# A change to a kernel

A Trainium2 kernel in raw Bass. Each change is traced through the code before it is run; then its result is given, and at the end why.

## The inputs

From the reference program:

~~~python
kernel_name = 'mk_conv_seq_d2_conv_nchw512_2d7994'
~~~

The reference program's inputs, by name, type and shape:

~~~text
x: float32 [8, 512, 32, 32]
L0_conv_gn_w: float32 [512]
L0_conv_gn_b: float32 [512]
L0_conv_qkv_w: float32 [1536, 512]
L0_conv_out_w: float32 [512, 512]
L0_conv_out_b: float32 [512]
L1_conv_gn_scale: float32 [512]
L1_conv_gn_bias: float32 [512]
L1_conv_wq: float32 [512, 512]
L1_conv_bq: float32 [512]
L1_conv_wk: float32 [512, 512]
L1_conv_bk: float32 [512]
L1_conv_wv: float32 [512, 512]
L1_conv_bv: float32 [512]
L1_conv_wp: float32 [512, 512]
L1_conv_bp: float32 [512]
~~~

## The kernel

This version passes the check below. Parts that the changes do not touch are left out, as marked.

~~~python
from contextlib import ExitStack
import concourse.bass as bass
from concourse import mybir
ALU = mybir.AluOpType
ACT = mybir.ActivationFunctionType
F32 = mybir.dt.float32
F32R = mybir.dt.float32r
AX_X = mybir.AxisListType.X
P = 128
B, C, N = 8, 512, 1024
KT = C // P
JT = N // P
HEADS, HD = 8, 64
PAIRS = HEADS // 2
QU = 256
TILES = QU // P
UNITS = N // QU
HALF = 512
TURNS = JT // 2
PROBS = 4
SCALE = float(C) ** -0.5
EPS0, EPS1 = 1e-5, 1e-6
GROUPS = 32
V_GNW, V_GNB, V_OB, V_GS, V_GB, V_BQ, V_BK, V_BV, V_BP = range(9)
W_QK, W_V, W_O, W_Q1, W_K1, W_P1, W_V1 = 0, 8, 12, 16, 20, 24, 28
CHUNKS = W_Q1
def f(ap):
    return ap.bitcast(F32)
def wait(eng, sem, value):
    if isinstance(value, int) and value <= 0:
        return
    eng.wait_ge(sem, value)
def wait_apart(eng, sem, value, passed):
    eng.wait_ge(sem, value)
    eng.sem_inc(passed, 1)
class Slots:
    def __init__(self, pre, items, act_kinds, dve_kinds, whole=None):
        self.pre, self.items = pre, items
        self.act_kinds, self.dve_kinds = act_kinds, dve_kinds
        self.pos = {it: n for n, it in enumerate(items)}
        self.act = self.running(items, act_kinds)
        self.dve = self.running(items, dve_kinds)
        self.pre_act = self.running(pre, act_kinds)
        self.pre_dve = self.running(pre, dve_kinds)
        w = whole or self
        self.per_full, self.per_act, self.per_dve = len(w.items), w.act[-1], w.dve[-1]
    @staticmethod
    def running(items, kinds):
        counts = [0]
        for it in items:
            counts.append(counts[-1] + (it[0] in kinds))
        return counts
    def slot(self, it):
        return self.pos[it] % 2
    def full(self, b, it):
        return b * self.per_full + (len(self.pre) + self.pos[it] + 1)
    def act_done(self, b, it):
        return b * self.per_act + (self.pre_act[-1] + self.act[self.pos[it] + 1])
    def dve_done(self, b, it):
        return b * self.per_dve + (self.pre_dve[-1] + self.dve[self.pos[it] + 1])
    def act_before(self, b):
        return b * self.per_act + self.pre_act[-1]
    def dve_before(self, b):
        return b * self.per_dve + self.pre_dve[-1]
# ... lines 65 to 79 left out
def over_batches(eng, body):
    body(0, False)
    with eng.Fori(1, B - 1, 1) as b:
        body(b, False)
    body(B - 1, True)
def split_weights(nc, x, w_in, v_in, t_in, scratch, w_m_dram, vecs, tables, b2, norm, n_hi, n_lo):
    with ExitStack() as ctx:
        def sb(name, shape, dt=F32):
            return ctx.enter_context(nc.sbuf_tensor(name, shape, dt))
        def sem(name):
            return ctx.enter_context(nc.semaphore(name))
# ... lines 91 to 97 left out
        prod = ctx.enter_context(nc.psum_tensor("w_prod", [P, KT, HALF], F32))
        bias = ctx.enter_context(nc.psum_tensor("w_bias", [P, HALF], F32))
        group = ctx.enter_context(nc.psum_tensor("first_group", [P, 2, HALF], F32))
# ... lines 101 to 111 left out
            def load(g):
                sp.dma_start(raw[:, g % 2], w_in[:, 4 * g:4 * g + 4, :]).then_inc(loaded[g % 2], 16)
            def store(g):
                sp.wait_ge(lo_done, g + 1)
                sp.dma_start(scratch[:, 4 * g:4 * g + 4], f(both[:, g % 2])).then_inc(stored[g % 2], 16)
# ... lines 117 to 135 left out
            def hi(g):
                act.wait_ge(loaded[g % 2], 16 * (g // 2 + 1))
                if g >= 2:
                    act.wait_ge(stored[g % 2], 16 * (g // 2))
                nc.scalar.activation(both[:, g % 2, :, 0, :], raw[:, g % 2], ACT.Copy).then_inc(hi_done, 1)
# ... lines 141 to 150 left out
            def lo(g):
                dve.wait_ge(hi_done, g + 1)
                nc.vector.tensor_tensor(both[:, g % 2, :, 1, :], raw[:, g % 2], f(both[:, g % 2, :, 0, :]),
                                        ALU.subtract).then_inc(lo_done, 1)
# ... lines 155 to 188 left out
        def _(pool):
            pool.wait_ge(small_in, 32)
            norm.power(pool, group_read, 2)
            for ct in range(KT):
                norm.tile_lo(pool, 0, ct, first_x[:, ct], n_hi[:, ct], n_lo[:, ct])
class Norm:
    CHAIN = 6
# ... lines 196 to 216 left out
    def half_stats(self, ct, k, x):
        self.nc.vector.bn_stats(self.stats[:, ct, k, :], x[:, k * HALF:(k + 1) * HALF]).then_inc(self.halves, 1)
    def join_halves(self, dve, n, ct):
        v = self.nc.vector
        wait_apart(dve, self.halves, n * (2 * KT) + (2 * ct + 2), self.passed)
        v.bn_aggr(self.mv[:, ct, :], self.stats[:, ct].rearrange("p a b -> p (a b)")).then_inc(self.tiles, 1)
    def tile_stats(self, dve, n, ct, x):
        for k in range(2):
            self.half_stats(ct, k, x)
        self.join_halves(dve, n, ct)
    def mean_matmul(self, pe, n, out):
        pe.wait_ge(self.tiles, n * KT + KT)
        return self.nc.tensor.matmul(out, self.averager, self.mv[:, :, 0], start=True, stop=True)
    def after_means(self, dve, n, psum, released, released_count):
        v = self.nc.vector
        v.tensor_copy(self.gmean[:], psum).then_inc(released, 1)
        dve.wait_ge(released, released_count)
        dve.wait_ge(self.tiles, n * KT + KT)
        v.tensor_tensor(self.dev[:], self.mv[:, :, 0], self.gmean[:], ALU.subtract).then_inc(self.chain, 1)
        dve.wait_ge(self.chain, n * self.CHAIN + 1)
        v.tensor_tensor(self.var[:], self.dev[:], self.dev[:], ALU.mult).then_inc(self.chain, 1)
        dve.wait_ge(self.chain, n * self.CHAIN + 2)
        v.tensor_tensor(self.var[:], self.var[:], self.mv[:, :, 1], ALU.add).then_inc(self.chain, 1)
    def var_matmul(self, pe, n, out):
        pe.wait_ge(self.chain, n * self.CHAIN + 3)
        return self.nc.tensor.matmul(out, self.averager, self.var[:], start=True, stop=True)
    def after_vars(self, second, psum, released):
        self.nc.vector.tensor_scalar(self.vareps[:], psum, self.affine[second][2], None, ALU.add).then_inc(released, 1)
    def power(self, pool, released, released_count):
        pool.wait_ge(released, released_count)
        self.nc.gpsimd.tensor_tensor(self.rstd[:], self.vareps[:], self.minus_half, ALU.pow
                                     ).then_inc(self.rstd_ready, 1)
    def coefficients(self, dve, n, second):
        v = self.nc.vector
        weight, shift, _ = self.affine[second]
        dve.wait_ge(self.rstd_ready, n + 1)
        v.tensor_tensor(self.a[:], self.rstd[:], weight, ALU.mult).then_inc(self.chain, 1)
        dve.wait_ge(self.chain, n * self.CHAIN + 4)
        v.tensor_tensor(self.ma[:], self.gmean[:], self.a[:], ALU.mult).then_inc(self.chain, 1)
        dve.wait_ge(self.chain, n * self.CHAIN + 5)
        v.tensor_tensor(self.b[:], shift, self.ma[:], ALU.subtract).then_inc(self.chain, 1)
    def tile_hi(self, act, n, ct, x, out):
        act.wait_ge(self.chain, n * self.CHAIN + 6)
        self.nc.scalar.activation(out, x, ACT.Identity, bias=self.b[:, ct:ct + 1],
                                  scale=self.a[:, ct:ct + 1]).then_inc(self.hi_done, 1)
    def tile_mid(self, dve, n, ct, x):
        dve.wait_ge(self.chain, n * self.CHAIN + 6)
        dve.wait_ge(self.hi_done, n * KT + (ct + 1))
        self.nc.vector.tensor_scalar(x, x, self.a[:, ct:ct + 1], self.b[:, ct:ct + 1], ALU.mult, ALU.add
                                     ).then_inc(self.mid_done, 1)
    def tile_lo(self, pool, n, ct, x, hi, out):
        pool.wait_ge(self.mid_done, n * KT + (ct + 1))
        self.nc.gpsimd.tensor_tensor(out, x, f(hi), ALU.subtract).then_inc(self.lo_done, 1)
def three(nc, out, w_hi, w_lo, m_hi, m_lo, first, last):
    nc.tensor.matmul(out, w_hi, m_hi, start=first, stop=False)
    nc.tensor.matmul(out, w_hi, m_lo, start=False, stop=False)
    return nc.tensor.matmul(out, w_lo, m_hi, start=False, stop=last)
def attend_heads(nc, x, x1, scratch, vecs, ident, norm, n_hi, n_lo):
    with ExitStack() as ctx:
        def sb(name, shape, dt=F32):
            return ctx.enter_context(nc.sbuf_tensor(name, shape, dt))
        def sem(name):
            return ctx.enter_context(nc.semaphore(name))
        U = HEADS * UNITS
        TILES_KEPT = 6
        LAG = 2
        BEHIND = 3
# ... lines 284 to 286 left out
        q_st = sb("q_st", [P, 2, N], F32R)
        k_hi = sb("k_hi", [P, 2, N], F32R)
        k_lo = sb("k_lo", [P, 2, N], F32R)
        probs = sb("probs", [P, TILES_KEPT, N])
        pt_hi = sb("pt_hi", [P, TURNS, 2, QU], F32R)
        pt_lo = sb("pt_lo", [P, TURNS, 2, QU], F32R)
        side = sb("side", [P, 2, QU])
        o_mid = sb("o_mid", [P, 2, N])
        o_hi = sb("o_hi", [P, PAIRS, N], F32R)
        o_lo = sb("o_lo", [P, PAIRS, N], F32R)
        x_in = sb("x_in", [P, 2, N])
        neg_max = sb("neg_max", [P, TILES_KEPT])
        total = sb("total", [P, TILES_KEPT])
        inverse = sb("inverse", [P, TILES_KEPT])
        slot = ctx.enter_context(nc.psum_tensor("slot", [P, 2, 2 * HALF], F32))
        turn = ctx.enter_context(nc.psum_tensor("turn", [P, 2, 2, QU], F32))
        mix = ctx.enter_context(nc.psum_tensor("mix", [P, 2, HALF], F32))
        x_loaded = [sem("x_loaded0"), sem("x_loaded1")]
        qk_loaded = [sem("wqk_loaded0"), sem("wqk_loaded1")]
        v_loaded = [sem(f"wv_loaded{i}") for i in range(4)]
        o_loaded = [sem(f"wo_loaded{i}") for i in range(4)]
        r_loaded = [sem(f"residual_loaded{i}") for i in range(KT)]
        y_stored = [sem(f"y_stored{i}") for i in range(KT)]
        scale_passed = sem("scale_passed")
        zeroed = sem("zeroed")
        slot_full = sem("slot_full")
        act_released = sem("act_released")
        dve_released = sem("dve_released")
        q_hi_ready = sem("q_hi_ready")
        k_hi_twice = sem("k_hi_twice")
        max_ready = sem("max_ready")
        inverse_ready = sem("inverse_ready")
        probs_ready = sem("probs_ready")
        turn_full = sem("turn_full")
        turn_hi = sem("turn_hi")
        turn_lo = sem("turn_lo")
        mixed = sem("mixed")
        side_ready = sem("side_ready")
        mix_added = sem("mix_added")
        pair_hi = sem("pair_hi")
        pair_lo = sem("pair_lo")
        STATS_AT, MEANS_AT, VARS_AT, COEF_AT, NORM_AT = 4, 22, 24, 25, 27
        def projected_at(s):
            if s >= U:
                return HEADS, s - U
            if s % 2 == 0 and s // UNITS + 1 < HEADS:
                return s // UNITS + 1, (s % UNITS) // 2
            return None
        def order(last):
            items = []
            for s in range(U):
                items.append(("S", s, 0))
                if projected_at(s):
                    items.append(("QK",) + projected_at(s))
                items.append(("S", s, 1))
                if s < LAG:
                    items += [("V", 2 * s), ("V", 2 * s + 1)]
                if s in (MEANS_AT, VARS_AT):
                    items.append(("GN", s))
            if not last:
                items += [("QK", HEADS, 0), ("QK", HEADS, 1)]
            return items + [("OUT", m) for m in range(KT)]
        pre = [("QK", 0, 0), ("QK", 0, 1)]
        ring = Slots(pre, order(False), ("V", "QK", "S"), ("V", "QK", "GN", "OUT"))
        ring_last = Slots(pre, order(True), ring.act_kinds, ring.dve_kinds, ring)
        def x_count(b, k):
            return b * (8 * 2 * KT) + 16 * (k // 2 + 1)
        def x1_tile(m):
            return (4, 5, 2, 3)[m]
        block = ctx.enter_context(nc.Block())
        @block.sync
        def _(sp):
            def load_x(b, last, i):
                if last:
                    sp.wait_ge(y_stored[i], 16)
                source = x1[0] if last else x[b + 1]
                sp.dma_start(x_in[:, i % 2], source[i * P:(i + 1) * P, :]).then_inc(x_loaded[i % 2], 16)
            def load_qk(h):
                sp.dma_start(f(w_qk[:, h % 2].rearrange("p a k m -> p (a k m)")),
                             scratch[:, W_QK + h % HEADS].rearrange("p a n -> p (a n)")).then_inc(qk_loaded[h % 2], 16)
            def load_vo(c, chunk, loaded):
                sp.dma_start(f(w_vo[:, c]), scratch[:, chunk + c]).then_inc(loaded[c], 16)
            for c in range(2):
# ... lines 370 to 372 left out
            def body(b, last):
                r = ring_last if last else ring
                def store(m):
                    sp.wait_ge(dve_released, r.dve_done(b, ("OUT", m)))
                    sp.dma_start(x1[b, m * P:(m + 1) * P, :], probs[:, x1_tile(m), :]).then_inc(y_stored[m], 16)
# ... lines 378 to 407 left out
                for m in range(KT):
                    if not last:
                        sp.wait_ge(slot_full, r.full(b, ("OUT", m)))
                        load_vo(m, W_V, v_loaded)
# ... lines 412 to 418 left out
        def _(pe):
# ... lines 420 to 437 left out
            def body(b, last):
                r = ring_last if last else ring
                def project_v(i):
                    r.wait_free(pe, act_released, dve_released, b, ("V", i))
                    for kt in range(KT):
                        if i == 0:
                            pe.wait_ge(v_loaded[kt], b * 16 + 16)
                        for jj in range(2):
                            js = slice((2 * i + jj) * P, (2 * i + jj + 1) * P)
                            mm = three(nc, slot[:, r.slot(("V", i)), jj * HALF:(jj + 1) * HALF],
                                       n_hi[:, kt, js], n_lo[:, kt, js],
                                       w_vo[:, kt, 0, :], w_vo[:, kt, 1, :], kt == 0, kt == KT - 1)
                    mm.then_inc(slot_full, 1)
# ... lines 451 to 469 left out
                def turn_item(u, a):
                    if a == 0:
                        pe.wait_ge(probs_ready, b * (TILES * U) + TILES * (u + 1))
                    wait(pe, turn_lo, b * (TURNS * U) + (TURNS * u + a - 1))
                    for jj in range(2):
                        for t in range(TILES):
                            mm = nc.tensor.transpose(turn[:, a % 2, jj, t * P:(t + 1) * P],
                                                     probs[:, (TILES * u + t) % TILES_KEPT,
                                                           (2 * a + jj) * P:(2 * a + jj + 1) * P], ident)
                    mm.then_inc(turn_full, 1)
                def mix_item(k):
# ... lines 481 to 484 left out
                    if a == 0:
                        wait(pe, mix_added, b * U + (u - 1))
                    for n, part in enumerate((pt_hi, pt_lo)):
                        for jj in range(2):
                            mm = nc.tensor.matmul(mix[:, u % 2, 0:QU], vt[:, 2 * a + jj, u // UNITS, :], part[:, a, jj, :],
                                                  start=(n == 0 and a + jj == 0),
                                                  stop=(n == 1 and a == TURNS - 1 and jj == 1))
# ... lines 492 to 506 left out
                def group_stats(s, product):
                    r.wait_free(pe, act_released, dve_released, b, ("GN", s))
                    product(pe, b + 1, slot[:, r.slot(("GN", s)), 0:KT]).then_inc(slot_full, 1)
                for s in range(U + LAG):
                    part = projected_at(s)
                    for a in range(TURNS):
                        if s >= LAG:
# ... lines 514 to 517 left out
                        if s >= U:
                            if not last:
                                project_qk(r, b, *part, [a])
                        elif a == 0 or a == (3 if part else 2):
                            scores(s, int(a > 0))
                        elif part and a < 3:
                            project_qk(r, b, *part, [2 * a - 2, 2 * a - 1])
                    if s < LAG:
                        project_v(2 * s)
                        project_v(2 * s + 1)
                    if s == MEANS_AT:
                        group_stats(s, norm.mean_matmul)
                    if s == VARS_AT:
                        group_stats(s, norm.var_matmul)
                for k in range(TURNS * U - BEHIND, TURNS * U):
# ... lines 533 to 541 left out
        def _(act):
            def qk_hi(r, b, h, half):
                at = r.slot(("QK", h, half)) if h else half
                act.wait_ge(slot_full, r.full(b, ("QK", h, half)) if h else 1 + half)
                cols = slice(half * HALF, (half + 1) * HALF)
                nc.scalar.activation(q_st[0:HD, h % 2, cols], slot[0:HD, at, 0:HALF], ACT.Copy, scale=SCALE
                                     ).then_inc(q_hi_ready, 1)
                nc.scalar.activation(k_hi[HD:P, h % 2, cols], slot[HD:P, at, 0:HALF], ACT.Copy).then_inc(act_released, 1)
            def k_hi_again(r, b, h, half):
                cols = slice(half * HALF, (half + 1) * HALF)
                act.wait_ge(act_released, r.act_done(b, ("QK", h, half)) if h else 1 + half)
                nc.scalar.activation(k_hi[0:HD, h % 2, cols], f(k_hi[HD:P, h % 2, cols]), ACT.Copy).then_inc(k_hi_twice, 1)
            for half in range(2):
                qk_hi(ring, 0, 0, half)
                k_hi_again(ring, 0, 0, half)
            def body(b, last):
                r = ring_last if last else ring
                def v_hi(i):
                    act.wait_ge(slot_full, r.full(b, ("V", i)))
                    for jj in range(2):
                        src = slot[:, r.slot(("V", i)), jj * HALF:(jj + 1) * HALF].rearrange("p (g e d) -> p g e d", g=PAIRS, e=2)
                        dst = vt[:, 2 * i + jj].rearrange("p (g e) (w d) -> p g (e w) d", e=2, w=2)[:, :, 0:4:3]
                        done = nc.scalar.activation(dst, src, ACT.Copy)
                    done.then_inc(act_released, 1)
                def exponentials(u, t):
                    i = TILES * u + t
                    act.wait_ge(max_ready, b * (TILES * U) + (i + 1))
                    wait(act, turn_full, b * (TURNS * U) + TURNS * (u - 2))
                    k = i % TILES_KEPT
                    for m in range(KT):
                        if i == x1_tile(m):
                            wait(act, y_stored[m], b * 16)
                    nc.scalar.activation(probs[:, k, :], slot[:, r.slot(("S", u, t)), :], ACT.Exp,
                                         bias=neg_max[:, k:k + 1], accum_out=total[:, k:k + 1]).then_inc(act_released, 1)
                def turn_his(u, a):
                    act.wait_ge(turn_full, b * (TURNS * U) + (TURNS * u + a + 1))
                    wait(act, mixed, b * (TURNS * U) + (TURNS * (u - 1) + a + 1))
                    nc.scalar.activation(pt_hi[:, a], turn[:, a % 2], ACT.Copy).then_inc(turn_hi, 1)
                def sides(u):
                    odd = (u // UNITS) % 2
                    to, frm = (slice(HD, P), slice(0, HD)) if odd else (slice(0, HD), slice(HD, P))
                    act.wait_ge(mixed, b * (TURNS * U) + TURNS * (u + 1))
                    wait(act, mix_added, b * U + (u - 1))
                    nc.scalar.activation(side[to, u % 2, :], mix[frm, u % 2, 0:QU], ACT.Copy).then_inc(side_ready, 1)
                def pair_his(u):
                    g = u // (2 * UNITS)
                    act.wait_ge(mix_added, b * U + (u + 1))
                    nc.scalar.activation(o_hi[:, g, :], o_mid[:, g % 2], ACT.Copy).then_inc(pair_hi, 1)
                for s in range(U + LAG + 2):
                    turned = LAG <= s < U + LAG
                    part = projected_at(s) if s < U + (0 if last else LAG) else None
                    if turned:
                        turn_his(s - LAG, 0)
                    if LAG < s <= U:
                        exponentials(s - 1, 1)
                    if turned:
                        turn_his(s - LAG, 1)
                    if s < U and part:
                        exponentials(s, 0)
                    if turned:
                        turn_his(s - LAG, 2)
                    if 0 <= s - LAG - 1 < U:
                        sides(s - LAG - 1)
                    if s < U and not part:
                        exponentials(s, 0)
                    if turned and s >= U:
                        turn_his(s - LAG, 3)
                    if part:
                        qk_hi(r, b, *part)
                    if turned and s < U:
                        turn_his(s - LAG, 3)
                    if part:
                        k_hi_again(r, b, *part)
                    if s < LAG:
                        exponentials(s, 1)
                        v_hi(2 * s)
                        v_hi(2 * s + 1)
                    if s >= LAG + 1 and (s - LAG - 1) % (2 * UNITS) == 2 * UNITS - 1:
                        pair_his(s - LAG - 1)
                    if NORM_AT <= s < NORM_AT + KT:
                        ct = s - NORM_AT
                        act.wait_ge(x_loaded[ct % 2], x_count(b, KT + ct))
                        norm.tile_hi(act, b + 1, ct, x_in[:, ct % 2], n_hi[:, ct])
            over_batches(act, body)
        @block.vector
        def _(dve):
            nc.vector.memset(f(k_lo[HD:P, :, :]), 0.0).then_inc(zeroed, 1)
            def qk_lo(r, b, h, half):
                at = r.slot(("QK", h, half)) if h else half
                dve.wait_ge(q_hi_ready, b * (2 * HEADS) + (2 * h + half + 1))
                s = slot[:, at, 0:HALF]
                cols = slice(half * HALF, (half + 1) * HALF)
                nc.vector.scalar_tensor_tensor(q_st[HD:P, h % 2, cols], s[0:HD], SCALE, f(q_st[0:HD, h % 2, cols]),
                                               ALU.mult, ALU.subtract)
                dve.wait_ge(act_released, r.act_done(b, ("QK", h, half)) if h else 1 + half)
                nc.vector.tensor_tensor(k_lo[0:HD, h % 2, cols], s[HD:P], f(k_hi[HD:P, h % 2, cols]), ALU.subtract
                                        ).then_inc(dve_released, 1)
            for half in range(2):
                qk_lo(ring, 0, 0, half)
            def body(b, last):
                r = ring_last if last else ring
                def v_lo(i):
                    dve.wait_ge(act_released, r.act_done(b, ("V", i)))
                    for jj in range(2):
                        src = slot[:, r.slot(("V", i)), jj * HALF:(jj + 1) * HALF].rearrange("p (g e d) -> p g e d", g=PAIRS, e=2)
                        heads = vt[:, 2 * i + jj].rearrange("p (g e) (w d) -> p g (e w) d", e=2, w=2)
                        done = nc.vector.tensor_tensor(heads[:, :, 1:3], src, f(heads[:, :, 0:4:3]), ALU.subtract)
                    done.then_inc(dve_released, 1)
                def maxima(u, t):
                    k = (TILES * u + t) % TILES_KEPT
                    dve.wait_ge(slot_full, r.full(b, ("S", u, t)))
                    nc.vector.tensor_reduce(neg_max[:, k:k + 1], slot[:, r.slot(("S", u, t)), :], AX_X, ALU.max,
                                            negate=True).then_inc(max_ready, 1)
                def inverses(u, t):
                    k = (TILES * u + t) % TILES_KEPT
                    dve.wait_ge(act_released, r.act_done(b, ("S", u, t)))
                    nc.vector.reciprocal(inverse[:, k:k + 1], total[:, k:k + 1]).then_inc(inverse_ready, 1)
                def turn_los(u, a):
                    dve.wait_ge(turn_hi, b * (TURNS * U) + (TURNS * u + a + 1))
                    nc.vector.tensor_tensor(pt_lo[:, a], turn[:, a % 2], f(pt_hi[:, a]), ALU.subtract).then_inc(turn_lo, 1)
                def add_sides(u):
                    own = slice(HD, P) if (u // UNITS) % 2 else slice(0, HD)
                    at = (u % UNITS) * QU
                    dve.wait_ge(side_ready, b * U + (u + 1))
                    g = u // (2 * UNITS)
                    if u % (2 * UNITS) == 0:
                        wait(dve, pair_lo, b * PAIRS + (g - 1))
                    nc.vector.tensor_tensor(o_mid[own, g % 2, at:at + QU], mix[own, u % 2, 0:QU], side[own, u % 2, :], ALU.add
                                            ).then_inc(mix_added, 1)
                def residual(m):
                    dve.wait_ge(slot_full, r.full(b, ("OUT", m)))
                    dve.wait_ge(r_loaded[m], b * 16 + 16)
                    y = probs[:, x1_tile(m), :]
                    nc.vector.scalar_tensor_tensor(y, slot[:, r.slot(("OUT", m)), :], vecs[:, V_OB, m:m + 1], y,
                                                   ALU.add, ALU.add).then_inc(dve_released, 1)
                for s in range(U + LAG + 2):
                    turned = LAG <= s < U + LAG
                    part = projected_at(s) if s < U + (0 if last else LAG) else None
                    if turned:
                        turn_los(s - LAG, 0)
                    if LAG < s <= U:
                        inverses(s - 1, 1)
                    if s < U:
                        maxima(s, 0)
                    if turned:
                        turn_los(s - LAG, 1)
                        if s < U and part:
                            inverses(s, 0)
                        turn_los(s - LAG, 2)
                    if 0 <= s - LAG - 1 < U:
                        add_sides(s - LAG - 1)
                    if s < U and not (part and turned):
                        inverses(s, 0)
                    if LAG <= s < U and not part:
                        maxima(s, 1)
                    if turned and s >= U:
                        turn_los(s - LAG, 3)
                    if part:
                        qk_lo(r, b, *part)
                    if turned and s < U:
                        turn_los(s - LAG, 3)
                    if LAG <= s < U and part:
                        maxima(s, 1)
                    if s < LAG:
                        maxima(s, 1)
                        inverses(s, 1)
                        v_lo(2 * s)
                        v_lo(2 * s + 1)
                    if STATS_AT <= s <= STATS_AT + 4 * KT and s % 2 == 0:
                        ct, k = (s - STATS_AT) // 4, (s - STATS_AT) // 2 % 2
                        if k == 0 and ct > 0:
                            norm.join_halves(dve, b + 1, ct - 1)
                        if ct < KT:
                            dve.wait_ge(x_loaded[ct % 2], x_count(b, ct))
                            norm.half_stats(ct, k, x_in[:, ct % 2])
                    if s == MEANS_AT:
                        dve.wait_ge(slot_full, r.full(b, ("GN", s)))
                        norm.after_means(dve, b + 1, slot[:, r.slot(("GN", s)), 0:KT], dve_released,
                                         r.dve_done(b, ("GN", s)))
                    if s == VARS_AT:
                        dve.wait_ge(slot_full, r.full(b, ("GN", s)))
                        norm.after_vars(int(last), slot[:, r.slot(("GN", s)), 0:KT], dve_released)
                    if s == COEF_AT:
                        norm.coefficients(dve, b + 1, int(last))
                    if NORM_AT <= s < NORM_AT + KT:
                        norm.tile_mid(dve, b + 1, s - NORM_AT, x_in[:, (s - NORM_AT) % 2])
                for m in range(KT):
                    residual(m)
            over_batches(dve, body)
        @block.gpsimd
        def _(pool):
            def body(b, last):
                r = ring_last if last else ring
                def normalise(u, t):
                    k = (TILES * u + t) % TILES_KEPT
                    wait_apart(pool, inverse_ready, b * (TILES * U) + (TILES * u + t + 1), scale_passed)
                    nc.gpsimd.tensor_scalar(probs[:, k, :], probs[:, k, :], inverse[:, k:k + 1], 1.0,
                                            ALU.mult, ALU.mult).then_inc(probs_ready, 1)
                def pair_los(u):
                    g = u // (2 * UNITS)
                    pool.wait_ge(pair_hi, b * PAIRS + (g + 1))
                    nc.gpsimd.tensor_tensor(o_lo[:, g, :], o_mid[:, g % 2], f(o_hi[:, g, :]), ALU.subtract
                                            ).then_inc(pair_lo, 1)
                for s in range(U + LAG + 2):
# ... lines 746 to 751 left out
                    if s >= LAG + 2 and (s - LAG - 2) % (2 * UNITS) == 2 * UNITS - 1:
                        pair_los(s - LAG - 2)
                    if s == VARS_AT:
                        norm.power(pool, dve_released, r.dve_done(b, ("GN", s)))
                    if NORM_AT <= s < NORM_AT + KT:
                        ct = s - NORM_AT
                        norm.tile_lo(pool, b + 1, ct, x_in[:, ct % 2], n_hi[:, ct], n_lo[:, ct])
            over_batches(pool, body)
def attend_single(nc, x1, out, w_in, w_m_dram, vecs, b2, ident, norm, n_hi, n_lo):
    with ExitStack() as ctx:
        def sb(name, shape, dt=F32):
            return ctx.enter_context(nc.sbuf_tensor(name, shape, dt))
        def sem(name):
            return ctx.enter_context(nc.semaphore(name))
# ... lines 766 to 783 left out
        slot = ctx.enter_context(nc.psum_tensor("slot1", [P, 2, 2 * HALF], F32))
        turn = ctx.enter_context(nc.psum_tensor("turn1", [P, 2, 2, QU], F32))
        mix = ctx.enter_context(nc.psum_tensor("mix1", [P, 2, HALF], F32))
# ... lines 787 to 805 left out
        U = UNITS
        MEANS_AT, VARS_AT = 1, 2
        def order(last):
            items = [("Q", 0), ("V", 0), ("V", 1)]
            for s in range(U):
                items += [("S", s, 0), ("S", s, 1)]
                if s + 1 < U:
                    items.append(("Q", s + 1))
                if s == 0:
                    items += [("V", 2), ("V", 3)]
                if not last and s in (MEANS_AT, VARS_AT):
                    items.append(("GN", s))
            return items if last else items + [("K", m) for m in range(KT)]
# ... lines 819 to 821 left out
        def x_count(b, k):
            return b * (8 * 2 * KT) + 16 * (k // 2 + 1)
        chunks = [(w, kt) for w in (w_k, w_q, w_m) for kt in range(KT)]
        STAGED = PROBS * N // HALF
        def staged(i):
            i %= STAGED
            return probs[:, i // 2, (i % 2) * HALF:(i % 2 + 1) * HALF]
        block = ctx.enter_context(nc.Block())
        @block.sync
        def _(sp):
            def load_x(b, i):
                sp.dma_start(x_in[:, i % 2], x1[b, i * P:(i + 1) * P, :]).then_inc(x_loaded[i % 2], 16)
            for i, (w, kt) in enumerate(chunks):
                if i >= STAGED:
                    sp.wait_ge(w_lo, i - STAGED + 1)
                source = w_m_dram[:, kt] if w is w_m else w_in[:, (W_K1 if w is w_k else W_Q1) + kt, :]
                sp.dma_start(staged(i), source).then_inc(w_loaded[i], 16)
            def body(b, last):
                def residual(u):
                    wait(sp, y_stored[u % 2], b * 32 + 16 * (u // 2))
                    sp.dma_start(y[:, u % 2], x1[b, :, u * QU:(u + 1) * QU].rearrange("(k p) n -> p k n", p=P)
                                 ).then_inc(y_loaded[u % 2], 16)
                def store(u):
                    sp.wait_ge(mix_added, b * (KT * U) + KT * (u + 1))
                    sp.dma_start(out[b, :, u * QU:(u + 1) * QU].rearrange("(k p) n -> p k n", p=P), y[:, u % 2]
                                 ).then_inc(y_stored[u % 2], 16)
                if not last:
                    for i in range(2):
                        sp.wait_ge(norm.lo_done, b * KT + (B * KT + KT - 1 + i))
                        load_x(b + 1, i)
                residual(0)
                residual(1)
                if not last:
                    for i in range(2, 4):
                        sp.wait_ge(norm.tiles, b * KT + (B * KT + KT + i - 1))
# ... lines 857 to 863 left out
                residual(3)
                if not last:
                    for i in range(2, 4):
                        sp.wait_ge(norm.lo_done, b * KT + (B * KT + KT + i - 1))
# ... lines 868 to 874 left out
        def _(pe):
            def project_k(r, b, m, n):
                at = m % 2 if n is b else r.slot(("K", m))
                if n is b:
                    if m >= 2:
                        pe.wait_ge(act_released, m - 1)
# ... lines 881 to 884 left out
                for kt in range(KT):
                    if m == 0:
                        pe.wait_ge(norm.lo_done, n * KT + (B * KT + kt + 1))
                    if m == 0 and n is b:
                        pe.wait_ge(w_lo, kt + 1)
                    for half in range(2):
# ... lines 891 to 896 left out
            def body(b, last):
                r = ring_last if last else ring
                def project_v(i):
                    r.wait_free(pe, act_released, dve_released, b, ("V", i))
                    for jj in range(2):
                        js = slice((2 * i + jj) * P, (2 * i + jj + 1) * P)
                        for kt in range(KT):
                            mm = three(nc, slot[:, r.slot(("V", i)), jj * HALF:(jj + 1) * HALF],
                                       n_hi[:, kt, js], n_lo[:, kt, js], w_m[:, kt, 0, :], w_m[:, kt, 1, :],
                                       kt == 0, kt == KT - 1)
                    mm.then_inc(slot_full, 1)
                def project_q(u):
                    r.wait_free(pe, act_released, dve_released, b, ("Q", u))
                    cols = slice(u * QU, (u + 1) * QU)
                    for m in range(KT):
                        for kt in range(KT):
                            ms = slice(m * P, (m + 1) * P)
                            mm = three(nc, slot[:, r.slot(("Q", u)), m * QU:(m + 1) * QU],
                                       w_q[:, kt, 0, ms], w_q[:, kt, 1, ms],
                                       n_hi[:, kt, cols], n_lo[:, kt, cols], kt == 0, kt == KT - 1)
                    mm.then_inc(slot_full, 1)
# ... lines 918 to 930 left out
                def turn_item(u, a):
                    if a == 0:
                        pe.wait_ge(probs_ready, b * (TILES * U) + TILES * (u + 1))
                    wait(pe, turn_lo, b * (TURNS * U) + (TURNS * u + a - 1))
                    for jj in range(2):
                        for t in range(TILES):
                            mm = nc.tensor.transpose(turn[:, a % 2, jj, t * P:(t + 1) * P],
                                                     probs[:, (TILES * u + t) % PROBS,
                                                           (2 * a + jj) * P:(2 * a + jj + 1) * P], ident)
                    mm.then_inc(turn_full, 1)
                def mixes(u):
                    pe.wait_ge(turn_lo, b * (TURNS * U) + TURNS * (u + 1))
                    if u == 0:
                        pe.wait_ge(dve_released, r.dve_done(b, ("V", 3)))
                    for ot in range(KT):
                        wait(pe, mix_added, b * (KT * U) + (KT * u + ot - 1))
                        os = slice(ot * P, (ot + 1) * P)
                        for j in range(JT):
                            mm = three(nc, mix[:, ot % 2, 0:QU], v_hi[:, j, os], v_lo[:, j, os], pt_hi[:, j, :], pt_lo[:, j, :],
                                       j == 0, j == JT - 1)
                        mm.then_inc(mix_full, 1)
                def group_stats(s, product):
                    r.wait_free(pe, act_released, dve_released, b, ("GN", s))
                    product(pe, b + (B + 1), slot[:, r.slot(("GN", s)), 0:KT]).then_inc(slot_full, 1)
# ... lines 955 to 961 left out
                for s in range(U):
# ... lines 963 to 968 left out
                    if s == 0:
                        project_v(2)
                        project_v(3)
                    if not last and s == MEANS_AT:
                        group_stats(s, norm.mean_matmul)
                    if not last and s == VARS_AT:
                        group_stats(s, norm.var_matmul)
                    if s >= 1:
                        mixes(s - 1)
                for a in range(TURNS):
                    turn_item(U - 1, a)
                    if not last:
                        project_k(r, b, a, b + 1)
                mixes(U - 1)
            over_batches(pe, body)
        @block.scalar
        def _(act):
            def split_hi(i):
                w, kt = chunks[i]
                act.wait_ge(w_loaded[i], 16)
                nc.scalar.activation(w[:, kt, 0, :], staged(i), ACT.Copy).then_inc(w_hi, 1)
            def k_his(r, b, m, n):
                at = m % 2 if n is b else r.slot(("K", m))
                act.wait_ge(slot_full, m + 1 if n is b else r.full(b, ("K", m)))
                nc.scalar.activation(k_hi[:, m], slot[:, at, :], ACT.Identity,
                                     bias=vecs[:, V_BK, m:m + 1]).then_inc(act_released, 1)
# ... lines 995 to 999 left out
            def body(b, last):
                r = ring_last if last else ring
                def v_his(i):
                    act.wait_ge(slot_full, r.full(b, ("V", i)))
                    nc.scalar.activation(v_hi[:, 2 * i:2 * i + 2].rearrange("p j c -> p (j c)"),
                                         slot[:, r.slot(("V", i)), :], ACT.Copy).then_inc(act_released, 1)
                def q_his(u):
                    act.wait_ge(slot_full, r.full(b, ("Q", u)))
                    for m in range(KT):
                        done = nc.scalar.activation(q_hi[:, m], slot[:, r.slot(("Q", u)), m * QU:(m + 1) * QU],
                                                    ACT.Identity, bias=vecs[:, V_BQ, m:m + 1])
                    done.then_inc(act_released, 1)
                def exponentials(u, t):
                    k = (TILES * u + t) % PROBS
                    act.wait_ge(max_ready, b * (TILES * U) + (TILES * u + t + 1))
                    wait(act, turn_full, b * (TURNS * U) + TURNS * (u - 1))
                    nc.scalar.activation(probs[:, k, :], slot[:, r.slot(("S", u, t)), :], ACT.Exp, scale=SCALE,
                                         bias=neg_max[:, k:k + 1], accum_out=total[:, k:k + 1]).then_inc(act_released, 1)
                def turn_his(u, a):
                    act.wait_ge(turn_full, b * (TURNS * U) + (TURNS * u + a + 1))
                    if a == 0:
                        wait(act, mix_full, b * (KT * U) + KT * u)
                    nc.scalar.activation(pt_hi[:, 2 * a:2 * a + 2, :], turn[:, a % 2], ACT.Copy).then_inc(turn_hi, 1)
                def next_norm(ct):
                    act.wait_ge(x_loaded[ct % 2], x_count(b, KT + ct))
                    norm.tile_hi(act, b + (B + 1), ct, x_in[:, ct % 2], n_hi[:, ct])
# ... lines 1026 to 1028 left out
                for s in range(U):
                    if s >= 1:
                        turn_his(s - 1, 0)
                        turn_his(s - 1, 1)
                    if s >= 1:
                        turn_his(s - 1, 2)
                    exponentials(s, 0)
                    if s >= 1:
                        turn_his(s - 1, 3)
                    if not last and s == U - 1:
                        next_norm(2)
                        next_norm(3)
# ... lines 1041 to 1043 left out
                    if s == 0:
                        v_his(2)
                        v_his(3)
                    if not last and s == U - 2:
                        next_norm(0)
                        next_norm(1)
                for a in range(TURNS):
                    turn_his(U - 1, a)
                    if not last:
                        k_his(r, b, a, b + 1)
            over_batches(act, body)
        @block.vector
        def _(dve):
            def split_lo(i):
                w, kt = chunks[i]
                dve.wait_ge(w_hi, i + 1)
                nc.vector.tensor_tensor(w[:, kt, 1, :], staged(i), f(w[:, kt, 0, :]), ALU.subtract).then_inc(w_lo, 1)
            def k_los(r, b, m, n):
                at = m % 2 if n is b else r.slot(("K", m))
                dve.wait_ge(act_released, m + 1 if n is b else r.act_done(b, ("K", m)))
                nc.vector.scalar_tensor_tensor(k_lo[:, m], slot[:, at, :], vecs[:, V_BK, m:m + 1],
                                               f(k_hi[:, m]), ALU.add, ALU.subtract).then_inc(dve_released, 1)
# ... lines 1066 to 1070 left out
            def body(b, last):
                r = ring_last if last else ring
                def v_los(i):
                    dve.wait_ge(act_released, r.act_done(b, ("V", i)))
                    nc.vector.tensor_tensor(v_lo[:, 2 * i:2 * i + 2].rearrange("p j c -> p (j c)"),
                                            slot[:, r.slot(("V", i)), :],
                                            f(v_hi[:, 2 * i:2 * i + 2].rearrange("p j c -> p (j c)")),
                                            ALU.subtract).then_inc(dve_released, 1)
                def q_los(u):
                    dve.wait_ge(act_released, r.act_done(b, ("Q", u)))
                    for m in range(KT):
                        done = nc.vector.scalar_tensor_tensor(
                            q_lo[:, m], slot[:, r.slot(("Q", u)), m * QU:(m + 1) * QU], vecs[:, V_BQ, m:m + 1],
                            f(q_hi[:, m]), ALU.add, ALU.subtract)
                    done.then_inc(dve_released, 1)
                def maxima(u, t):
                    k = (TILES * u + t) % PROBS
                    n = b * (TILES * U) + (TILES * u + t + 1)
                    dve.wait_ge(slot_full, r.full(b, ("S", u, t)))
                    nc.vector.tensor_reduce(neg_raw[:, k:k + 1], slot[:, r.slot(("S", u, t)), :], AX_X, ALU.max,
                                            negate=True).then_inc(raw_ready, 1)
                    dve.wait_ge(raw_ready, n)
                    nc.vector.tensor_scalar(neg_max[:, k:k + 1], neg_raw[:, k:k + 1], SCALE, None, ALU.mult
                                            ).then_inc(max_ready, 1)
                def inverses(u, t):
                    k = (TILES * u + t) % PROBS
                    dve.wait_ge(act_released, r.act_done(b, ("S", u, t)))
                    nc.vector.reciprocal(inverse[:, k:k + 1], total[:, k:k + 1]).then_inc(inverse_ready, 1)
                def turn_los(u, a):
                    dve.wait_ge(turn_hi, b * (TURNS * U) + (TURNS * u + a + 1))
                    nc.vector.tensor_tensor(pt_lo[:, 2 * a:2 * a + 2, :], turn[:, a % 2],
                                            f(pt_hi[:, 2 * a:2 * a + 2, :]), ALU.subtract).then_inc(turn_lo, 1)
                def finish(u):
                    dve.wait_ge(y_loaded[u % 2], b * 32 + 16 * (u // 2 + 1))
                    for ot in range(KT):
                        dve.wait_ge(mix_full, b * (KT * U) + (KT * u + ot + 1))
                        part = y[:, u % 2, ot]
                        nc.vector.scalar_tensor_tensor(part, mix[:, ot % 2, 0:QU], b2[:, ot:ot + 1], part, ALU.add, ALU.add
                                                       ).then_inc(mix_added, 1)
                def next_stats(i):
                    dve.wait_ge(x_loaded[i % 2], x_count(b, i))
                    norm.tile_stats(dve, b + (B + 1), i, x_in[:, i % 2])
                q_los(0)
                v_los(0)
                v_los(1)
                if not last:
                    next_stats(0)
                    next_stats(1)
                for s in range(U):
                    if s >= 1:
                        turn_los(s - 1, 0)
                        turn_los(s - 1, 1)
                    maxima(s, 0)
                    if s >= 1:
                        turn_los(s - 1, 2)
                    inverses(s, 0)
                    if s >= 1:
                        turn_los(s - 1, 3)
                    if not last and s == U - 1:
                        for ct in (2, 3):
                            norm.tile_mid(dve, b + (B + 1), ct, x_in[:, ct % 2])
                    maxima(s, 1)
                    inverses(s, 1)
                    if s + 1 < U:
                        q_los(s + 1)
                    if s == 0:
                        v_los(2)
                        v_los(3)
                        if not last:
                            next_stats(2)
                            next_stats(3)
                    if not last and s == MEANS_AT:
                        dve.wait_ge(slot_full, r.full(b, ("GN", s)))
                        norm.after_means(dve, b + (B + 1), slot[:, r.slot(("GN", s)), 0:KT], dve_released,
                                         r.dve_done(b, ("GN", s)))
                    if not last and s == VARS_AT:
                        dve.wait_ge(slot_full, r.full(b, ("GN", s)))
                        norm.after_vars(1, slot[:, r.slot(("GN", s)), 0:KT], dve_released)
                        norm.coefficients(dve, b + (B + 1), 1)
                    if s >= 1:
                        finish(s - 1)
                    if not last and s == U - 2:
                        for ct in (0, 1):
                            norm.tile_mid(dve, b + (B + 1), ct, x_in[:, ct % 2])
                for a in range(TURNS):
                    turn_los(U - 1, a)
                    if not last:
                        k_los(r, b, a, b + 1)
                finish(U - 1)
            over_batches(dve, body)
        @block.gpsimd
        def _(pool):
            def body(b, last):
                r = ring_last if last else ring
                def normalise(s, t):
                    k = (TILES * s + t) % PROBS
                    wait_apart(pool, inverse_ready, b * (TILES * U) + (TILES * s + t + 1), scale_passed)
                    nc.gpsimd.tensor_scalar(probs[:, k, :], probs[:, k, :], inverse[:, k:k + 1], 1.0,
                                            ALU.mult, ALU.mult).then_inc(probs_ready, 1)
                def next_norm(ct):
                    norm.tile_lo(pool, b + (B + 1), ct, x_in[:, ct % 2], n_hi[:, ct], n_lo[:, ct])
                for s in range(U):
                    normalise(s, 0)
                    if not last and s == U - 1:
                        next_norm(2)
                        next_norm(3)
                    normalise(s, 1)
                    if not last and s == VARS_AT:
                        norm.power(pool, dve_released, r.dve_done(b, ("GN", s)))
                    if not last and s == U - 2:
                        next_norm(0)
                        next_norm(1)
            over_batches(pool, body)
def two_attentions(nc, x, w_in, v_in, t_in, out):
    x1 = nc.dram_tensor("x1", (B, C, N), F32, kind="Internal").ap()
    scratch = nc.dram_tensor("w_split_dram", (P, CHUNKS, 2, HALF), F32, kind="Internal").ap()
    w_m_dram = nc.dram_tensor("w_m_dram", (P, KT, C), F32, kind="Internal").ap()
    with ExitStack() as ctx:
        def sb(name, shape, dt=F32):
            return ctx.enter_context(nc.sbuf_tensor(name, shape, dt))
        def sem(name):
            return ctx.enter_context(nc.semaphore(name))
# ... lines 1193 to 1203 left out
def kernel(**inputs):
# ... lines 1205 to 1207 left out
    def host(name):
        return np.asarray(inputs[name])
    def contraction_first(wt):
        return wt.reshape(KT, P, -1).transpose(1, 0, 2)
# ... lines 1212 to 1227 left out
    for name, a in (("x", x), ("w_in", w_in), ("v_in", v_in), ("t_in", t_in)):
        arrays[name] = np.ascontiguousarray(a)
        args.append(nc.dram_tensor(name, a.shape, mybir.dt.from_np(a.dtype), kind="ExternalInput").ap())
    out = nc.dram_tensor("out", (B, C, N), F32, kind="ExternalOutput").ap()
# ... lines 1232 to 1235 left out
~~~

## The check

Each version is built for the chip and then run in the instruction-level simulator with its race detector on. The run must end, and the outputs must be finite and agree with the reference within bounds. A version can fail by a data race, a semaphore race, a deadlock, NaN or inf, wrong values, a read of memory that it has not written, or a refusal by the build. The simulator fills memory that was never written with NaN and refuses most reads of bytes that still belong to an earlier tile. The race detector takes semaphore waits and drains, with what follows from them, as order. Queue order serves between TensorE's matmuls and transposes, except in the row-tile case below; on another engine it does not order a compute instruction's write after an earlier compute instruction's read, whatever the distance. It also counts as data races, when nothing orders them, two engines on one PSUM bank and 32-partition quadrant, reads included; two matmuls from different row tiles of one tiling mode into one bank and quadrant; and two Pool instructions in which different Q7 cores both read or both write the same 16 partitions, the cores being counted from each operand's start partition. A wait on an engine's compute instruction covers its earlier compute instructions. Most reads of SBUF or PSUM bytes last written under another tensor's name are refused, padding included.

## Change 1, to the kernel above

~~~diff
--- before.py
+++ after.py
@@ -325,7 +325,7 @@
         mix_added = sem("mix_added")
         pair_hi = sem("pair_hi")
         pair_lo = sem("pair_lo")
-        STATS_AT, MEANS_AT, VARS_AT, COEF_AT, NORM_AT = 4, 22, 24, 25, 27
+        STATS_AT, MEANS_AT, VARS_AT, COEF_AT, NORM_AT = 4, 21, 23, 24, 27
         def projected_at(s):
             if s >= U:
                 return HEADS, s - U
@@ -592,9 +592,12 @@
                     part = projected_at(s) if s < U + (0 if last else LAG) else None
                     if turned:
                         turn_his(s - LAG, 0)
+                    after_qk = projected_at(s - 1) is not None
+                    if turned and after_qk:
+                        turn_his(s - LAG, 1)
                     if LAG < s <= U:
                         exponentials(s - 1, 1)
-                    if turned:
+                    if turned and not after_qk:
                         turn_his(s - LAG, 1)
                     if s < U and part:
                         exponentials(s, 0)
@@ -679,6 +682,8 @@
                     part = projected_at(s) if s < U + (0 if last else LAG) else None
                     if turned:
                         turn_los(s - LAG, 0)
+                    if LAG < s <= U and projected_at(s - 1):
+                        maxima(s - 1, 1)
                     if LAG < s <= U:
                         inverses(s - 1, 1)
                     if s < U:
@@ -700,8 +705,6 @@
                         qk_lo(r, b, *part)
                     if turned and s < U:
                         turn_los(s - LAG, 3)
-                    if LAG <= s < U and part:
-                        maxima(s, 1)
                     if s < LAG:
                         maxima(s, 1)
                         inverses(s, 1)
~~~

### Trace

1. Hunks, in order.
 - Constants: MEANS_AT 22→21, VARS_AT 24→23, COEF_AT 25→24. These move the GN items in `order`, PE `group_stats`, the DVE statistics steps and Pool `power`. They touch `slot` and the semaphores slot_full, dve_released, chain and rstd_ready.
 - ACT: when `projected_at(s - 1)` is not None, `turn_his(s-2,1)` goes before `exponentials(s-1,1)`. Touches `turn` bank 1, pt_hi[:,1] and probs.
 - DVE: `maxima(s,1)` of a projecting step s>=2 leaves step s.
 - It reappears in step s+1 after `turn_los(.,0)`. Touches neg_max and max_ready.

2. Are the statistics complete for the earlier means? With STATS_AT=4, joins run at s=8, 12, 16 and 20. The last gives `tiles` n*KT+4 on DVE at s=20. PE `mean_matmul` at s=21 waits for exactly that. DVE adds chain 1..3 at 21, and PE `var_matmul` at 23 waits for 3. Pool powers at 23, and DVE coefficients at 24 wait `rstd_ready` n+1. First use stays at 27, behind chain 6. The order holds.

3. Do ring order and queue order still agree? U=32, and QK items occur at even s<28. Ring: S(21,0)[p], S(21,1)[p+1], GN21[p], S(22,0)[p+1], QK[p], S(22,1)[p+1], S(23,0)[p], S(23,1)[p+1], GN23[p], S(24,0)[p+1]. ACT releases S(21,1), S(22,0), QK, S(22,1), S(23,0) in that order. DVE releases GN21, QK(22), GN23, so `r.dve_done(b, ("GN", s))` names the right increment. Steps 21 and 23 have no part, so maxima(s,1) still precedes GN on DVE.

4. Is any maximum lost or doubled? The removed set is even s in 2..26. The new condition `LAG < s <= U and projected_at(s - 1)` gives s-1=2,4,...,26: the same set. Steps s<LAG keep their own call. max_ready order stays (u,0), (u,1), (u+1,0), since the moved call precedes `maxima(s, 0)`. Exponential (u,1) still waits 2u+2.

5. Can the delayed exponential lock with turn_his(.,1)? First trip, s=3: ACT runs turn_his(1,0), turn_his(1,1), exp(2,1). turn_full for (1,1) needs PE past scores(3,0). That item takes the slot of QK(1,1), two places back, released by ACT and DVE in step 2. `wait_free` and `scores` bodies are left out; by ring spacing nothing requires S(2,1) to be free. turn_item(1,1) waits turn_lo 4, which is (0,3), finished in DVE step 2. No cycle here.

6. Second half of that step: PE a=2 issues turn_item(1,2) after turn_lo 5, which is turn_los(1,0), and that precedes the moved maxima. Then scores(3,1) takes S(2,1)'s slot and needs exp(2,1). Its maximum is the second DVE action, and ACT reaches exp(2,1) before turn_his(1,2). DVE inverses(2,1) waits for that exponential, which needs nothing later from DVE. The chain moves.

7. Do the GN items break this spacing? At s=22 and s=24 the preceding step is odd. ACT therefore takes the exponential first, as S(22,0) and S(24,0) need, because they reuse S(21,1) and S(23,1). At s=23 the preceding item pair is QK, S(22,1) with no GN, so scores(23,0) needs only QK. Step s=27 repeats this pattern.

8. The tail: projected_at(32)=(8,0) makes after_qk true at s=33, but `LAG < s <= U` excludes the exponential, so only turn_his 0 and 1 run, in their old order. At s=32, projected_at(31) is None.

9. Do PSUM or SBUF reuses lose an order? `turn[:,0]` and `turn[:,1]` are one 2 KiB bank each. Early turn_his(u,1) reads bank 1 while DVE reads bank 0. pt_hi[:,1] is overwritten only after `mixed` 4(u-1)+2, mix_item(u-1,1), which BEHIND=3 puts around turn_item(u,0); the call lines are left out. Slot banks of S(s-1,1) stay owned until its exponential, which waits max_ready, so the two readers do not meet. neg_max index i repeats after six tiles; DVE has already waited that old exponential in inverses.

10. Pool stall: `power` at s=23 waits GN23, which needs PE through turn_item(21,3), hence normalise(21,1), an earlier tile. DVE inverses (22,1) and (23,0) precede its GN. Pool's normalise calls are left out; nothing printed ties them to later steps. GN21 and var reuse gmean and vareps only behind the previous norm's chain and rstd_ready waits.

11. Nothing printed produces a cycle or an unordered access. The riskiest move is turn_his(.,1) ahead of exp(s-1,1). It closes on S(s,0) reusing the QK slot, a spacing kept by placing both GN items on odd steps. The forecast is a pass, with remaining doubt in the left-out PE and Pool lines.

Verdict before the run: it passes the check (chance of passing: 88 in 100).

### Result

The version passed the check.

## Why change 1 passed

A near version deadlocked:

~~~text
DeadlockException: Deadlock detected!
simulate(): machine quiescent with 52 timeline(s) still parked — deadlock:
  core 0 I-11039: parked on SemWait { wait: SyncWait { sync_type: semaphore, id: 150, ant_name: Some("act_released"), wait_mode: sem_ge_imm, wait_value: Some(64), wait_reg: None }, receive_overhead_ns: 7 }
  core 0 I-13586: parked on SemWait { wait: SyncWait { sync_type: semaphore, id: 155, ant_name: Some("inverse_ready"), wait_mode: sem_ge_imm, wait_value: Some(46), wait_reg: None }, receive_overhead_ns: 8 }
[cut]
~~~

From that version to this one:

~~~diff
--- before.py
+++ after.py
@@ -326,5 +326,5 @@
         pair_hi = sem("pair_hi")
         pair_lo = sem("pair_lo")
-        STATS_AT, MEANS_AT, VARS_AT, COEF_AT, NORM_AT = 4, 22, 24, 25, 27
+        STATS_AT, MEANS_AT, VARS_AT, COEF_AT, NORM_AT = 4, 21, 23, 24, 27
         def projected_at(s):
             if s >= U:
~~~

The riskiest place is ACT's early `turn_his(s - LAG, 1)` after a projecting step. It waits for `turn_item(s - LAG, 1)`, which PE issues after `scores(s, 0)`. So S(s,0) must not need the slot that the delayed `exponentials(s - 1, 1)` releases.

With `MEANS_AT` 21 and `VARS_AT` 23, the items before S(23,0) are QK and S(22,1). S(23,0) reuses the QK slot, which ACT and DVE release in step 22. The GN items follow odd steps, after which ACT keeps the exponential first.

The near version has `MEANS_AT` 22, giving QK, S(22,1), GN, S(23,0). Now S(23,0) takes S(22,1)'s slot. PE waits for exponential (22,1), ACT holds it behind `turn_his(21, 1)`, and that needs PE's later transpose: a cycle. The message fits. For batch 0, `act_done` of S(22,1) is 2 + 46 S + 4 V + 12 QK = 64, and `inverse_ready` 46 is what normalise of (22,1) waits for. The message does not say which engine is parked on 64; both `scores(23, 0)` and `inverses(22, 1)` likely wait there.

The deciding rule is the code's two-slot ring with in-order queues. The unchanged kernel had 22 too, but ran `exponentials(s - 1, 1)` before `turn_his(s - LAG, 1)`. `VARS_AT` 24 would set the same trap later; not run on its own.

On a chip. No chip run of this version is shown, and a pass in the simulator leaves that open.

The trace in hindsight. The forecast was right. Step 7 decided it: both GN items follow odd steps, where the exponential still comes first, and S(23,0) follows QK and S(22,1). Step 5 supplies the other half, that S(s,0) reuses the QK slot. The slot order, `turn_lo` 4 and 5, joins at 8, 12, 16 and 20, and the moved set 2 to 26 all recount correctly. Steps 5, 9 and 10 leaned on the left-out `wait_free`, `scores`, mix calls and Pool normalise calls; the pass settles those doubts for the simulator. The trace never worked out what 22 and 24 would have done, so the purpose of the constants was inferred from spacing rather than from a cycle.

To carry over. When an engine's release of a ring slot is moved behind a wait on another engine's later item, list the ring items at every step, including rare ones such as GN, and check that the item before that wait does not reuse the delayed slot.
